# A change to a kernel

A Trainium2 kernel in raw Bass. Each change is traced through the code before it is run; then its result is given, and at the end why.

## The inputs

From the reference program:

~~~python
kernel_name = 'mk_vit_tower_d1_tok_img512_r4_2026e4'
~~~

The reference program's inputs, by name, type and shape:

~~~text
x: float32 [64, 3, 224, 224]
L0_tok_w: float32 [128, 768]
L0_tok_b: float32 [128]
L0_attn_edge_index: int32 [2, 8192]
L0_attn_edge_attr: float32 [8192, 3]
L0_attn_q_w: float32 [128, 128]
L0_attn_q_b: float32 [128]
L0_attn_k_w: float32 [128, 128]
L0_attn_k_b: float32 [128]
L0_attn_v_w: float32 [128, 128]
L0_attn_v_b: float32 [128]
L0_attn_o_w: float32 [128, 128]
L0_attn_o_b: float32 [128]
L0_attn_eb_w: float32 [8, 3]
L0_attn_eb_b: float32 [8]
L0_ffn_gw1: float32 [128, 64]
L0_ffn_gb1: float32 [64]
L0_ffn_gw2: float32 [64, 8]
L0_ffn_gb2: float32 [8]
L0_ffn_we1: float32 [8, 128, 256]
L0_ffn_be1: float32 [8, 256]
L0_ffn_we2: float32 [8, 256, 128]
L0_ffn_be2: float32 [8, 128]
~~~

## The kernel

This version passes the check below. Parts that the changes do not touch are left out, as marked.

~~~python
from contextlib import ExitStack
import concourse.bass as bass
from concourse import mybir
ALU = mybir.AluOpType
ACT = mybir.ActivationFunctionType
F32 = mybir.dt.float32
BF16 = mybir.dt.bfloat16
U32 = mybir.dt.uint32
I32 = mybir.dt.int32
AX_X = mybir.AxisListType.X
P = 128
PATCH = 16
N = 196
HALF = N // 2
D = 128
H = 8
HD = D // H
NE = 8
HID = 256
EPS = 1e-5
RING = 4
LAST_LAG = 8
W2_FROM = 12
CH = 128
NPAIR = NE * (NE - 1) // 2
TO, W_LO, W_HI, XW = 2 * D, 2 * D + 1, 2 * D + 2, 2 * D + 4
HR = 8
XR = 10
WR = 6
WW = 2 * HID + 4
QUAD = 4
JUNK_ROW = float(1 << 20)
NUMBER = float(NE * NE)
STRIP = 32
ROW_BIAS, ROW_MAX, ROW_END = HD, HD + 1, HD + 2
PAIRS = H // 2
T_ORDER = (1, 0, 3, 2)
ROWS, PROJ, TURNED, S1, S2, PV = 0, 1, 2, 3, 5, 7
XBANKS, HBANKS, YBANKS = (0, 2), (3, 4, 5), (6, 7, 1)
class Image:
    def __init__(self, slot, it, lag, count):
        c = slot - lag
        self.ring = c % RING
        self.turn = it + c // RING
        self.ring2, self.turn2 = c % 2, RING // 2 * it + c // 2
        self.n = RING * it + c
        self.live = not isinstance(self.n, int) or 0 <= self.n < count
def wait(eng, sem, value):
    if not isinstance(value, int) or value > 0:
        eng.wait_ge(sem, value)
def freed(eng, *users):
    for img, sem, value in users:
        if img.live:
            wait(eng, sem, value)
            return
def strip(h):
    return h // QUAD, slice(STRIP * (h % QUAD), STRIP * (h % QUAD) + ROW_END)
def vit_block(nc, x, wtok, wqkv, wo, gw1, gw2, wexp, w2, b2, cols, rows, edges, attr, ebw, consts, tri,
              tokens, out):
    NB = x.shape[0]
    NK = x.shape[2]
    NT = NB * N
    TILES = 2 * NB
    SPAN = NT + CH
    SPANS = NPAIR // 2
    NCH = (NT + NPAIR * (CH - 1)) // CH
    EJ = edges.shape[2]
    assert NCH <= P
    with ExitStack() as ctx:
        def sb(name, shape, dt=F32):
            return ctx.enter_context(nc.sbuf_tensor(name, shape, dt))
        def sem(name):
            return ctx.enter_context(nc.semaphore(name))
        ps = ctx.enter_context(nc.psum_tensor("ps", [P, 8, 512], F32))
        xsort = nc.dram_tensor("xsort", ((SPANS + 1) * SPAN, XW), F32, kind="Internal").ap()
        wtok_s = sb("wtok_s", [P, NK, D])
        wqkv_s = sb("wqkv_s", [P, 5, D])
        wo_s = sb("wo_s", [P, D])
        gw1_s = sb("gw1_s", [P, D])
        gw2_s = sb("gw2_s", [P, NE])
        cols_s = sb("cols_s", [P, 6])
        vb_s = sb("vb_s", [HALF, 2, D])
        gb2_s = sb("gb2_s", [HALF, 2, NE])
# ... lines 84 to 89 left out
        plan_in = sb("plan_in", [P, 1 + 2 * NPAIR])
        chunk_row = plan_in[:, 0:1]
        row_steps = plan_in[:, 1:].rearrange("p (a e) -> p a e", a=2)
        lower = sb("lower", [HALF, 2, P], BF16)
        w2_s = sb("w2_s", [P, NPAIR, 2 * HID])
        b2_s = sb("b2_s", [P, NPAIR, 2 * D])
        room1 = sb("room1", [P, max(WR * WW, H * 2 * N)])
        edge_i = room1[:, 0:2 * EJ].bitcast(I32).rearrange("p (a j) -> p a j", a=2)
        edge_f = room1[:, 2 * EJ:4 * EJ].rearrange("p (a j) -> p a j", a=2)
# ... lines 99 to 139 left out
        shift2 = sb("shift2", [HALF, 2])
        room3 = sb("room3", [P, max(RING * 2, XR) * XW])
        xs = room3[0:HALF, 0:RING * 2 * XW].rearrange("p (r c w) -> p r c w", r=RING, c=2)
        xs_cols = sb("xs_cols", [P, N])
# ... lines 144 to 163 left out
        plan = sb("plan", [P, 5, NPAIR])
        limit = sb("limit", [P, NPAIR + 1])
        count_i = sb("count_i", [P, NPAIR], I32)
        chunk = sb("chunk", [P, 8])
        plan_i = sb("plan_i", [1, 2, P], I32)
        filler = sb("filler", [P, XW])
        one_col = sb("one_col", [1, 8])
        xg = room3[:, 0:XR * XW].rearrange("p (r w) -> p r w", r=XR)
        wring = room1[:, 0:WR * WW].rearrange("p (r w) -> p r w", r=WR)
        xg_cols = room2[:, 0:3 * CH].rearrange("p (r n) -> p r n", r=3)
        hid = room2[:, 3 * CH:15 * CH].rearrange("p (r j n) -> p r j n", r=3, j=4)
        ys = patches[:].rearrange("p r k n -> p (r k n)")[:, 0:XR * D].rearrange("p (r d) -> p r d", r=XR)
        c_embed, c_qkv, c_edge, c_misc = sem("c_embed"), sem("c_qkv"), sem("c_edge"), sem("c_misc")
        x_loaded = [sem(f"x_loaded{r}") for r in range(2)]
# ... lines 178 to 181 left out
        embed_done, hrows_done, xncols_done = sem("embed_done"), sem("hrows_done"), sem("xncols_done")
        q_done, k_done, v_done, s1_done, s2_done, pv_done = (
            sem(x) for x in ("q_done", "k_done", "v_done", "s1_done", "s2_done", "pv_done"))
        max_T, sums_T, att_T, o_done, xs_T, gate1_done, gate2_done, rank_done = (
            sem(x) for x in ("max_T", "sums_T", "att_T", "o_done", "xs_T", "gate1_done", "gate2_done", "rank_done"))
# ... lines 187 to 194 left out
            sem(x) for x in ("h2_ready", "stats2_ready", "mv2_ready", "rstd2_ready", "xs_ready"))
        logits_ready, top_ready, top_i_ready, top_f_ready, code_ready, hot_ready = (
            sem(x) for x in ("logits_ready", "top_ready", "top_i_ready", "top_f_ready", "code_ready", "hot_ready"))
        sign_ready, turned_ready, gate_d8_ready, gate_e_ready, gate_step, gate_d_ready, odds_ready, odds_step = (
            sem(x) for x in ("sign_ready", "turned_ready", "gate_d8_ready", "gate_e_ready", "gate_step",
                             "gate_d_ready", "odds_ready", "odds_step"))
        pos_mid = sem("pos_mid")
        w_ready, one_ready = sem("w_ready"), sem("one_ready")
        place_ready, base_mid, base_ready, pos_f_ready, pos_ready = (
            sem(x) for x in ("place_ready", "base_mid", "base_ready", "pos_f_ready", "pos_ready"))
        var_ready, var2_ready, ob_added = sem("var_ready"), sem("var2_ready"), sem("ob_added")
        shift_ready, shift2_ready = sem("shift_ready"), sem("shift2_ready")
        to_ready, tokens_in, steps_in = sem("to_ready"), sem("tokens_in"), sem("steps_in")
        plan_step, chunk_ready, chunk_T, plan_ready, filled = (
            sem(x) for x in ("plan_step", "chunk_ready", "chunk_T", "plan_ready", "filled"))
        w2_in = sem("w2_in")
        xg_loaded = [sem(f"xg_loaded{r}") for r in range(XR)]
        w_loaded = [sem(f"w_loaded{r}") for r in range(WR)]
        y_sent = [sem(f"y_sent{r}") for r in range(XR)]
        y_mid = sem("y_mid")
        xg_T, xg_ready, hid_done, hid_ready, y_done, y_ready = (
            sem(x) for x in ("xg_T", "xg_ready", "hid_done", "hid_ready", "y_done", "y_ready"))
        block = ctx.enter_context(nc.Block())
        def apart(eng, it):
            if not isinstance(it, int):
                eng.sem_inc(gone_on, 1)
        def slots(eng, slot):
            for t in range(NB + LAST_LAG):
                slot(t, 0)
        def place_of(c):
            return 2 * c if 2 * c < NCH else 2 * (c - (NCH + 1) // 2) + 1
        def chunks(one):
            for c in range(NCH):
                one(c)
        def tile_rows(n):
            return h_ring[:, n % HR]
        @block.sync
        def _(sp):
            sp.dma_start(wtok_s[:], wtok).then_inc(c_embed, 16)
            sp.dma_start(cols_s[:], cols).then_inc(c_embed, 16)
            sp.dma_start(patches[:, 0], x[0]).then_inc(x_loaded[0], 16)
            sp.dma_start(ident[:], consts[:, 0:P]).then_inc(c_embed, 16)
            sp.dma_start(wqkv_s[:], wqkv).then_inc(c_qkv, 16)
            sp.dma_start(vb_s[:], rows[0:1, 0:2 * D].to_broadcast([HALF, 2 * D]).rearrange(
                "p (c d) -> p c d", c=2)).then_inc(c_qkv, 16)
            sp.dma_start(wo_s[:], wo).then_inc(c_misc, 16)
# ... lines 241 to 251 left out
            def slot(t, it):
                a = Image(t, it, -1, NB)
                if a.live:
                    wait(sp, embed_done, a.n - 1)
                    apart(sp, it)
                    sp.dma_start(patches[:, a.ring2], x[bass.ds(a.n, 1)].rearrange("o p k n -> p (o k) n")).then_inc(
                        x_loaded[a.ring2], 16)
                if t == 1:
                    sp.wait_ge(memsets, 4)
                    spans = xsort.rearrange("(m r) w -> r m w", r=SPAN)
                    one = filler[:].rearrange("p (o w) -> p o w", o=1)
                    sp.dma_start(spans[0:CH], one.to_broadcast([P, SPANS + 1, XW])).then_inc(filled, 16)
                    sp.dma_start(spans[SPAN - CH:SPAN, 0:SPANS], one.to_broadcast([P, SPANS, XW])).then_inc(filled, 16)
                pair = t - W2_FROM
                if 0 <= pair < NPAIR:
                    sp.dma_start(w2_s[:, pair], w2[pair]).then_inc(w2_in, 16)
                    sp.dma_start(b2_s[:, pair], b2[pair:pair + 1, :].to_broadcast([P, 2 * D])).then_inc(w2_in, 16)
            slots(sp, slot)
            sp.wait_ge(plan_ready, 1)
            for r in range(RING):
                sp.wait_ge(rows_sent[r], 32 * len(range(r, NB, RING)))
            def load(c):
                ring, turn = c % XR, c // XR
                row = sp.value_load(plan_i[0:1, 0, place_of(c):place_of(c) + 1], min_val=0, max_val=SPANS * SPAN)
                wait(sp, y_sent[ring], 16 * turn)
                sp.dma_start(xg[:, ring], xsort[bass.ds(row, CH), :]).then_inc(xg_loaded[ring], 16)
            chunks(load)
            for r in range(XR):
                sp.wait_ge(y_sent[r], 16 * len(range(r, NCH, XR)))
        @block.gpsimd
        def _(pool):
            nc.gpsimd.memset(eb_wide[:], 0.0).then_inc(memsets, 1)
            nc.gpsimd.memset(xs[:, :, :, 2 * D:XW], 0.0).then_inc(memsets, 1)
            nc.gpsimd.memset(filler[:], 0.0).then_inc(memsets, 1)
            pool.wait_ge(memsets, 3)
            nc.gpsimd.memset(filler[:, TO:TO + 1].bitcast(U32), int(JUNK_ROW)).then_inc(memsets, 1)
            nc.gpsimd.memset(rowmax[:], 0.0).then_inc(memsets, 1)
            nc.gpsimd.memset(vaug[:, :, :, :, HD:2 * HD], 1.0).then_inc(memsets, 1)
            nc.gpsimd.memset(power[:], -0.5).then_inc(memsets, 1)
            nc.gpsimd.memset(limit[:], 0.0).then_inc(memsets, 1)
            nc.gpsimd.memset(one_col[:], 0.0).then_inc(memsets, 1)
            nc.gpsimd.memset(plan[:, 3], 1.0).then_inc(memsets, 1)
            pool.wait_ge(memsets, 10)
            pool.wait_ge(tokens_in, 16)
            pool.wait_ge(c_misc, 128)
            def edge_attributes():
                pool.wait_ge(edge_max, 4)
                for c in range(2):
                    pool.indirect_dma_start(attr_s[:, c, :], None, attr, bass.IndirectOffsetOnAxis(
                        ap=last_i[:, c:c + 1], axis=0)).then_inc(attr_in, 16)
            def rsqrt(out_, shift_, mv_, var_, ready, n, it):
                nc.gpsimd.tensor_scalar(shift_, mv_[:, :, 0], -1.0, None, ALU.mult).then_inc(ready[0], 1)
                nc.gpsimd.tensor_scalar(var_, mv_[:, :, 1], EPS, None, ALU.add).then_inc(ready[0], 1)
                pool.wait_ge(ready[0], 2 * (n + 1))
                apart(pool, it)
                nc.gpsimd.tensor_tensor(out_, var_, power[:], ALU.pow).then_inc(ready[1], 1)
                pool.wait_ge(ready[1], n + 1)
                apart(pool, it)
                nc.gpsimd.tensor_tensor(shift_, shift_, out_, ALU.mult).then_inc(ready[2], 1)
            def slot(t, it):
                i0, i1, i6, i7, i8 = (Image(t, it, lag, NB) for lag in (0, 1, 6, 7, 8))
                if t == 2:
                    edge_attributes()
                if i6.live:
                    pool.wait_ge(mv2_ready, 2 * (i6.n + 1))
                    wait(pool, xs_ready, 2 * i6.n)
                    rsqrt(rstd2[:], shift2[:], mv2, var2[:], (var2_ready, rstd2_ready, shift2_ready), i6.n, it)
                if i8.live:
                    pool.wait_ge(pos_ready, i8.n + 1)
                    pool.wait_ge(xs_ready, 2 * (i8.n + 1))
                    pool.wait_ge(to_ready, i8.n + 1)
                    pool.wait_ge(w_ready, 2 * (i8.n + 1))
                    if i8.n == 0:
                        pool.wait_ge(filled, 32)
                    for c in range(2):
                        pool.indirect_dma_start(
                            xsort, bass.IndirectOffsetOnAxis(ap=pos_i[:, i8.ring, c:c + 1], axis=0),
                            xs[:, i8.ring, c, :], None).then_inc(rows_sent[i8.ring], 16)
                if i1.live:
                    pool.wait_ge(xn_ready, 2 * (i1.n + 1))
                    nc.gpsimd.tensor_tensor(tile_rows(i1.n), tile_rows(i1.n), ob_s[:], ALU.add).then_inc(ob_added, 1)
                if i6.live:
                    wait(pool, rows_sent[i6.ring], 32 * i6.turn)
                    nc.gpsimd.tensor_scalar(xs[:, i6.ring, :, TO].bitcast(U32), tokens_s[:], float(N * i6.n), None,
                                            ALU.add).then_inc(to_ready, 1)
                if i0.live:
                    pool.wait_ge(mv_ready, 2 * (i0.n + 1))
                    wait(pool, xn_ready, 2 * i0.n)
                    rsqrt(rstd[:], shift[:], mv, var[:], (var_ready, rstd_ready, shift_ready), i0.n, it)
            slots(pool, slot)
            out_rows = out.rearrange("b n d -> (b n) d")
            def send(c):
                ring = c % XR
                pool.wait_ge(y_ready, c + 1)
                pool.indirect_dma_start(
                    out_rows, bass.IndirectOffsetOnAxis(ap=xg[:, ring, TO:TO + 1].bitcast(U32), axis=0),
                    ys[:, ring, :], None, bounds_check=NT - 1, oob_is_err=False).then_inc(y_sent[ring], 16)
            chunks(send)
        @block.scalar
        def _(act):
            act.dma_start(edge_i, edges).then_inc(c_edge, 16)
            act.dma_start(tok_no, consts[:, P + 2 * NPAIR:P + 2 * NPAIR + N + 1]).then_inc(c_edge, 16)
            act.dma_start(ebw_s[:], ebw[0:1, :].to_broadcast([HALF, 4 * H]).rearrange(
                "p (j h) -> p j h", j=4)).then_inc(c_edge, 16)
            act.wait_ge(c_embed, 48)
            def bias_rows():
                act.wait_ge(bias_T, 1)
                for g in range(2):
                    nc.scalar.activation(k_add[:, g], ps[:, TURNED, g * N:(g + 1) * N], ACT.Identity,
                                         bias=cols_s[:, 3 + g:4 + g]).then_inc(bias_done, 1)
            def normed(img, out_, in_, rstd_, shift_, sems):
                act.wait_ge(sems[0], img.n + 1)
                for c in range(2):
                    nc.scalar.activation(out_(c), in_(c), ACT.Identity, bias=shift_[:, c:c + 1], scale=rstd_[:, c:c + 1]).then_inc(
                                             sems[1], 1)
            def slot(t, it):
                i0, i1, i2, i3, i4, i5, i6, i7, i8 = (Image(t, it, lag, NB) for lag in range(9))
                for s in range(H):
                    if s == 3 and i7.live:
# ... lines 371 to 378 left out
                    if s == 7 and i4.live:
                        act.wait_ge(pv_done, 2 * (i4.n + 1))
                        wait(act, sums_T, i4.n)
                        nc.scalar.activation(sums[:], ps[:, PV, 0:2 * N].rearrange("p (g n) -> p g n", g=2),
# ... lines 383 to 420 left out
                        normed(i6, lambda c: xs[:, i6.ring, c, 0:D], lambda c: xs[:, i6.ring, c, D:2 * D], rstd2, shift2,
                               (shift2_ready, xs_ready))
                    if s % 2 == 0:
                        img, u = (i3, 0) if s == 6 else (i4, s // 2 + 1)
                        if img.live:
                            h = 2 * T_ORDER[u]
                            act.wait_ge(s2_done, PAIRS * img.n + u + 1)
                            wait(act, pv_done, 2 * img.n + h // QUAD - 1)
                            nc.scalar.activation(probs[:, h:h + 2].rearrange("p h c n -> p h (c n)"),
                                                 ps[0:HALF, S2:S2 + 2, 0:2 * N], ACT.Exp,
                                                 scale=float(HD) ** -0.5).then_inc(probs_ready, 1)
            slots(act, slot)
            AHEAD = 4
            def load(c):
                ring = c % WR
                p = act.value_load(plan_i[0:1, 1, place_of(c):place_of(c) + 1], min_val=0, max_val=NPAIR - 1)
                wait(act, hid_done, c - WR + 1)
                wait(act, hid_ready, 4 * (c - WR + 1))
                act.dma_start(wring[:, ring], wexp[bass.ds(p, 1)].rearrange("o p w -> p (o w)")).then_inc(
                    w_loaded[ring], 16)
            def turned(c):
                act.wait_ge(xg_T, c + 1)
                wait(act, hid_done, c - 2)
                nc.scalar.activation(xg_cols[:, c % 3], ps[:, XBANKS[c % 2], 0:CH], ACT.Copy).then_inc(xg_ready, 1)
            def gelu(c):
                r3, ring = c % 3, c % WR
                wait(act, y_done, c - 2)
                act.wait_ge(hid_done, c + 1)
                for j in range(4):
                    nc.scalar.activation(hid[:, r3, j], ps[:, HBANKS[r3], j * CH:(j + 1) * CH], ACT.Gelu,
                                         bias=wring[:, ring, 2 * HID + j:2 * HID + j + 1]).then_inc(hid_ready, 1)
                if c + 2 < NCH:
                    turned(c + 2)
                if c + AHEAD < NCH:
                    load(c + AHEAD)
            act.wait_ge(memsets, 10)
            nc.scalar.activation(one_col[:], one_col[:], ACT.Gelu).then_inc(one_ready, 1)
            act.wait_ge(plan_ready, 1)
            act.wait_ge(pv_done, 2 * NB)
            for c in range(AHEAD):
                load(c)
            turned(0)
            turned(1)
            chunks(gelu)
        @block.vector
        def _(dve):
            v = nc.vector
            dve.wait_ge(c_edge, 48)
            v.tensor_copy(edge_f, edge_i).then_inc(edge_step, 1)
            v.tensor_copy(tok_no16, tok_no[:, 0:N]).then_inc(edge_step, 1)
            v.memset(edge_last16, 0.0).then_inc(edge_step, 1)
            dve.wait_ge(edge_step, 3)
            for j in range(2):
                v.tensor_scalar(edge_ok[:, j], edge_f[:, j], 0.0, None, ALU.is_ge).then_inc(edge_step, 1)
            dve.wait_ge(edge_step, 5)
            for j in range(2):
                v.scalar_tensor_tensor(edge_ok[:, 2 + j], edge_f[:, j], float(N), edge_ok[:, j],
                                       ALU.is_lt, ALU.mult).then_inc(edge_step, 1)
            dve.wait_ge(edge_step, 7)
# ... lines 480 to 482 left out
            dve.wait_ge(edge_step, 9)
            def edge_hits(first, end):
                for j in range(first, end, 2):
                    before = 9 + 2 * j
                    for a in range(2):
                        if j:
                            dve.wait_ge(edge_step, before - 1 + a)
                        v.tensor_scalar(edge_hit[:, a], tok_no16, edge_f[:, 1, j + a:j + a + 1],
                                        edge_key[:, j + a:j + a + 1], ALU.is_equal, ALU.mult).then_inc(edge_step, 1)
                    for a in range(2):
                        dve.wait_ge(edge_step, before + 1 + a)
                        v.tensor_tensor(edge_last16[:, a], edge_last16[:, a], edge_hit[:, a],
                                        ALU.max).then_inc(edge_step, 1)
            def edge_end():
                es = 9 + 2 * EJ
                dve.wait_ge(edge_step, es)
                v.tensor_tensor(edge_hit[:, 0], edge_last16[:, 0], edge_last16[:, 1], ALU.max).then_inc(edge_step, 1)
                dve.wait_ge(edge_step, es + 1)
                v.tensor_scalar(edge_last, edge_hit[:, 0], 0.0, tok_no[:, N:N + 1], ALU.is_gt, ALU.mult).then_inc(
                    edge_step, 1)
                dve.wait_ge(edge_step, es + 2)
                v.tensor_tensor(edge_last, edge_last, edge_hit[:, 0], ALU.add).then_inc(edge_T, 1)
# ... lines 505 to 507 left out
            def norm_stats(rows_, ready, s_):
                for c in range(2):
                    v.bn_stats(s_[:, c], rows_[:, c]).then_inc(ready, 1)
            def norm_aggr(img, sems, s_, m_):
                dve.wait_ge(sems[0], 2 * (img.n + 1))
                for c in range(2):
                    v.bn_aggr(m_[:, c], s_[:, c]).then_inc(sems[1], 1)
            def column_bias():
# ... lines 516 to 524 left out
                for c in range(2):
                    for j in range(3):
                        v.scalar_tensor_tensor(eb[:, c], ebw_s[:, j], attr_s[:, c, j:j + 1],
                                               ebw_s[:, 3] if j == 0 else eb[:, c], ALU.mult, ALU.add).then_inc(
                                                   edge_max, 1)
                        dve.wait_ge(edge_max, 5 + 4 * c + j)
                    v.tensor_scalar(eb[:, c], eb[:, c], last[:, 1, c:c + 1], None, ALU.mult).then_inc(edge_max, 1)
                dve.wait_ge(bias_done, 2)
                first_k = kside[:, 0].rearrange("p g n -> p (g n)")
                v.tensor_tensor(first_k, ps[:, TURNED, 0:2 * N], first_k, ALU.add).then_inc(bias_done, 1)
            def slot(t, it):
                i0, i1, i2, i3, i4, i5, i6, i7, i8 = (Image(t, it, lag, NB) for lag in range(9))
                if t == 1:
                    edge_hits(EJ // 4, EJ // 2)
# ... lines 539 to 542 left out
                for s in range(H):
                    if s == 0 and i3.live:
                        dve.wait_ge(v_done, i3.n + 1)
                        if i7.live:
                            dve.wait_ge(gate2_done, i7.n + 1)
                        wait(dve, pv_done, 2 * (i3.n - 3))
                        v.tensor_tensor(vaug[:, i3.ring, :, :, 0:HD], ps[0:HALF, PROJ, 0:2 * D].rearrange(
                            "p (c h d) -> p c h d", c=2, h=H), vb_s[:].rearrange("p c (h d) -> p c h d", h=H),
# ... lines 551 to 559 left out
                    if s == 1 and i7.live:
# ... lines 561 to 563 left out
                        v.tensor_tensor(gate_e[:], top[:, i7.ring], top[:, i7.ring, :, 0:1].to_broadcast([HALF, 2, NE]),
                                        ALU.subtract).then_inc(gate_d8_ready, 1)
                    if s == 1 and i8.live:
                        n, pair_w = i8.n, xs[:, i8.ring]
                        dve.wait_ge(odds_ready, n + 1)
                        v.tensor_scalar(odds1[:], odds[:], 1.0, None, ALU.add).then_inc(odds_step, 1)
                        dve.wait_ge(odds_step, n + 1)
                        v.reciprocal(pair_w[:, :, W_LO], odds1[:]).then_inc(w_ready, 1)
# ... lines 572 to 577 left out
                    if s == 2 and i7.live:
                        dve.wait_ge(top_i_ready, 2 * (i7.n + 1))
                        v.tensor_scalar(top_f[:], top_i[:, :, 0:2], NUMBER, None, ALU.add).then_inc(top_f_ready, 1)
                    if s == 2 and i5.live:
                        dve.wait_ge(rden_ready, i5.n + 1)
# ... lines 583 to 595 left out
                    if s == 4 and i3.live:
                        dve.wait_ge(max_T, i3.n + 1)
                        q = qside[:, i3.ring].rearrange("p g n -> p (g n)")
                        v.tensor_tensor(q, q, ps[:, ROWS, 0:2 * N], ALU.subtract).then_inc(max_taken, 1)
                    if s == 5 and i1.live:
                        dve.wait_ge(k_done, i1.n + 1)
                        wait(dve, s2_done, PAIRS * (i1.n - 3))
                        if t == 1:
                            for g in range(2):
                                v.tensor_scalar(kside[:, i1.ring, g], ps[:, PROJ, g * N:(g + 1) * N],
                                                cols_s[:, 3 + g:4 + g], None, ALU.add).then_inc(k_ready, 1)
                        else:
                            v.tensor_tensor(kside[:, i1.ring].rearrange("p g n -> p (g n)"), ps[:, PROJ, 0:2 * N],
                                            k_add[:].rearrange("p g n -> p (g n)"), ALU.add).then_inc(k_ready, 2)
# ... lines 610 to 621 left out
                    if s == 6 and i5.live:
                        dve.wait_ge(o_done, i5.n + 1)
                        dve.wait_ge(ob_added, i5.n + 1)
                        wait(dve, rows_sent[i5.ring], 32 * i5.turn)
                        v.tensor_tensor(xs[:, i5.ring, :, D:2 * D], ps[0:HALF, TURNED, 0:2 * D].rearrange(
                            "p (c d) -> p c d", c=2), tile_rows(i5.n), ALU.add).then_inc(h2_ready, 1)
# ... lines 628 to 642 left out
                    if s % 2 == 0:
                        img, p = (i3, 3) if s == 0 else (i2, s // 2 - 1)
                        if img.live:
                            dve.wait_ge(s1_done, PAIRS * img.n + p + 1)
# ... lines 647 to 650 left out
                    if s == 7 and i7.live:
# ... lines 652 to 663 left out
                        dve.wait_ge(pos_f_ready, n + 1)
                        wait(dve, rows_sent[i7.ring], 32 * i7.turn)
                        v.scalar_tensor_tensor(pos_i[:, i7.ring], pos[:], -1.0, pos[:], ALU.mult, ALU.max).then_inc(
                            pos_ready, 1)
                        dve.wait_ge(turned_ready, n + 1)
                        v.scalar_tensor_tensor(gate_d[:], gate_e[:, :, 1], -1.0, turned_rec[:], ALU.add,
                                               ALU.mult).then_inc(gate_d_ready, 1)
            slots(dve, slot)
            steps = [0]
            def step(ins):
                steps[0] += 1
                ins.then_inc(plan_step, 1)
                dve.wait_ge(plan_step, steps[0])
            fin = base[:, NB % RING, 0]
            dve.wait_ge(base_ready, NB + 1)
            dve.wait_ge(memsets, 10)
            dve.wait_ge(steps_in, 16)
            count, rounded, ends, ones, hits = (plan[:, i] for i in range(5))
            expert, start, lim, off, row, last_pair, origin, way = (chunk[:, i:i + 1] for i in range(8))
            step(v.tensor_tensor(count, fin, first_row[:], ALU.subtract))
            step(v.tensor_scalar(limit[:, 0:NPAIR], count, -float(CH), 0.0, ALU.add, ALU.max))
            step(v.tensor_scalar(count, count, float(CH - 1), None, ALU.add))
            step(v.tensor_copy(count_i[:], count))
            step(v.tensor_scalar(count_i[:], count_i[:], 7, 7, ALU.logical_shift_right, ALU.logical_shift_left))
            step(v.tensor_copy(rounded, count_i[:]))
            step(v.tensor_tensor_scan(ends, ones, rounded, 0.0, ALU.mult, ALU.add))
            step(v.scalar_tensor_tensor(hits, ends, chunk_row, ones, ALU.is_le, ALU.mult, accum_out=expert))
            step(v.scalar_tensor_tensor(hits, ends, chunk_row, rounded, ALU.is_le, ALU.mult, accum_out=start))
            step(v.tensor_tensor(count, limit[:, 1:NPAIR + 1], limit[:, 0:NPAIR], ALU.subtract))
            step(v.scalar_tensor_tensor(hits, ends, chunk_row, count, ALU.is_le, ALU.mult, accum_out=lim))
            step(v.tensor_tensor(lim, lim, limit[:, 0:1], ALU.add))
            step(v.tensor_tensor(off, chunk_row, start, ALU.subtract))
            step(v.tensor_tensor(off, off, lim, ALU.min))
            step(v.scalar_tensor_tensor(hits, ends, chunk_row, row_steps[:, 0], ALU.is_le, ALU.mult, accum_out=origin))
            step(v.scalar_tensor_tensor(hits, ends, chunk_row, row_steps[:, 1], ALU.is_le, ALU.mult, accum_out=way))
            step(v.scalar_tensor_tensor(off, way, 1.0, off, ALU.add, ALU.mult))
            step(v.tensor_tensor(row, off, origin, ALU.add))
            v.tensor_scalar(last_pair, expert, float(NPAIR - 1), None, ALU.min).then_inc(chunk_ready, 1)
            dve.wait_ge(chunk_T, 1)
            v.tensor_copy(plan_i[:], ps[0:1, PROJ, 0:2 * P].rearrange("p (a c) -> p a c", a=2)).then_inc(plan_ready, 1)
            def based(c):
                ring, turn = c % XR, c // XR
                p = dve.value_load(plan_i[0:1, 1, place_of(c):place_of(c) + 1], min_val=0, max_val=NPAIR - 1)
                dve.wait_ge(xg_loaded[ring], 16 * (turn + 1))
                wait(dve, y_sent[ring], 16 * turn)
                b2_p = b2_s[:, bass.ds(p, 1), :].rearrange("p o d -> p (o d)")
                v.scalar_tensor_tensor(ys[:, ring], b2_p[:, 0:D], xg[:, ring, W_LO:W_LO + 1], xg[:, ring, D:2 * D],
                                       ALU.mult, ALU.add).then_inc(y_mid, 1)
                dve.wait_ge(y_mid, 3 * c + 1 - (c > 0))
                v.scalar_tensor_tensor(ys[:, ring], b2_p[:, D:2 * D], xg[:, ring, W_HI:W_HI + 1], ys[:, ring],
                                       ALU.mult, ALU.add).then_inc(y_mid, 1)
            def weighted(c):
                r3, ring = c % 3, c % XR
                dve.wait_ge(y_done, c + 1)
                v.scalar_tensor_tensor(ys[:, ring], ps[:, YBANKS[r3], 0:D], xg[:, ring, W_LO:W_LO + 1], ys[:, ring],
                                       ALU.mult, ALU.add).then_inc(y_mid, 1)
                dve.wait_ge(y_mid, 3 * (c + 1) + 2 * (c + 1 < NCH))
                v.scalar_tensor_tensor(ys[:, ring], ps[:, YBANKS[r3], D:2 * D], xg[:, ring, W_HI:W_HI + 1], ys[:, ring],
                                       ALU.mult, ALU.add).then_inc(y_ready, 1)
            def all_three(c):
                if c + 1 < NCH:
                    based(c + 1)
                weighted(c)
            dve.wait_ge(plan_ready, 1)
            dve.wait_ge(w2_in, 32 * NPAIR)
            based(0)
            chunks(all_three)
        @block.tensor
        def _(pe):
# ... lines 733 to 747 left out
            def embed(img, part):
                if part == 0:
                    pe.wait_ge(x_loaded[img.ring2], 16 * (img.turn2 + 1))
                for k in range(part * NK // 2, (part + 1) * NK // 2):
                    last_ = mm(ps[:, ROWS, 0:N], wtok_s[:, k], patches[:, img.ring2, k], start=(k == 0),
                               stop=(k == NK - 1))
                if part == 1:
                    last_.then_inc(embed_done, 1)
            def attend(img, g):
                pe.wait_ge(probs_ready, PAIRS * img.n + 2 * (g + 1))
                if g == 0:
                    pe.wait_ge(v_ready, img.n + 1)
                    wait(pe, sums_ready, img.n)
                for c in range(2):
                    for j in range(QUAD):
                        h = QUAD * g + j
                        last_ = mm(ps[2 * HD * j:2 * HD * (j + 1), PV, g * N:(g + 1) * N], vaug[:, img.ring, c, h],
                                   probs[:, h, c], start=(c == 0), stop=(c == 1))
                last_.then_inc(pv_done, 1)
            def slot(t, it):
                ahead, i0, i1, i2, i3, i4, i5, i6, i7, i8 = (Image(t, it, lag, NB) for lag in range(-1, 9))
                def scores(s):
                    rows_, p = (i3, 3) if s == 0 else (i2, s // 2 - 1)
                    turned_, u = (i3, 0) if s == 6 else (i4, s // 2 + 1)
                    if rows_.live:
                        wait(pe, max_ready, PAIRS * rows_.n + p)
# ... lines 774 to 910 left out
            def chunk_turn():
                pe.wait_ge(chunk_ready, 1)
                pe.wait_ge(plan_step, 18)
                for i, col in enumerate((4, 5)):
                    last_ = tr(ps[0:1, PROJ, i * P:(i + 1) * P], chunk[:, col:col + 1], ident[:])
                last_.then_inc(chunk_T, 1)
            def turn_x(c):
                ring, turn = c % XR, c // XR
                pe.wait_ge(xg_loaded[ring], 16 * (turn + 1))
                tr(ps[:, XBANKS[c % 2], 0:CH], xg[:, ring, 0:D], ident[:]).then_inc(xg_T, 1)
            def hidden(c):
                r3, ring, turn = c % 3, c % WR, c // WR
                pe.wait_ge(xg_ready, c + 1)
                pe.wait_ge(w_loaded[ring], 16 * (turn + 1))
                for j in range(4):
                    last_ = mm(ps[:, HBANKS[r3], j * CH:(j + 1) * CH], wring[:, ring, j * P:(j + 1) * P],
                               xg_cols[:, r3], start=True, stop=True)
                last_.then_inc(hid_done, 1)
            def outputs(c):
                r3 = c % 3
                p = pe.value_load(plan_i[0:1, 1, place_of(c):place_of(c) + 1], min_val=0, max_val=NPAIR - 1)
                wait(pe, y_ready, c - 2)
                pe.wait_ge(hid_ready, 4 * (c + 1))
                for e in range(2):
                    for j in range(2):
                        last_ = mm(ps[:, YBANKS[r3], e * D:(e + 1) * D], hid[:, r3, 2 * e + j],
                                   w2_s[:, bass.ds(p, 1), (2 * e + j) * D:(2 * e + j + 1) * D].rearrange(
                                       "p o d -> p (o d)"), start=(j == 0), stop=(j == 1))
                last_.then_inc(y_done, 1)
            def all_three(c):
                if c + 2 < NCH:
                    turn_x(c + 2)
                if c + 1 < NCH:
                    hidden(c + 1)
                outputs(c)
            chunk_turn()
            pe.wait_ge(w2_in, 32 * NPAIR)
            turn_x(0)
            turn_x(1)
            hidden(0)
            chunks(all_three)
def kernel(**inputs):
# ... lines 953 to 964 left out
    def in_strips(w):
        wide = np.zeros((H, STRIP) + w.shape[1:], f32)
        wide[:, 0:HD] = w.reshape((H, HD) + w.shape[1:])
        return wide.reshape((2, P) + w.shape[1:])
    def bias_strips(b, row):
        wide = in_strips(b).reshape(H, STRIP)
        wide[:, row] = 1.0
        return wide.reshape(2, P)
    wqkv = np.concatenate([in_strips(a["L0_attn_q_w"]), in_strips(a["L0_attn_k_w"]), a["L0_attn_v_w"][None]]).transpose(
        2, 0, 1)
    gh = a["L0_ffn_gw1"].shape[1]
# ... lines 976 to 983 left out
    b1 = a["L0_ffn_be1"].reshape(NE, 2, P).transpose(0, 2, 1)
    wexp = np.stack([np.concatenate([a["L0_ffn_we1"][i], a["L0_ffn_we1"][j], b1[i], b1[j]], axis=1) for i, j in pairs])
    w2 = np.stack([np.concatenate([w2[i], w2[j]], axis=1) for i, j in pairs])
    b2 = np.stack([np.concatenate([a["L0_ffn_be2"][i], a["L0_ffn_be2"][j]]) for i, j in pairs])
    cols = np.stack([a["L0_tok_b"], *bias_strips(a["L0_attn_q_b"], ROW_BIAS), *bias_strips(a["L0_attn_k_b"], ROW_MAX),
                     gb1], axis=1)
    rows = np.concatenate([a["L0_attn_v_b"]] * 2 + [a["L0_ffn_gb2"]] * 2 + [a["L0_attn_o_b"]] * 2)[None]
    ne = a["L0_attn_edge_index"].shape[1]
    edges = a["L0_attn_edge_index"].reshape(2, P, ne // P).transpose(1, 0, 2)
    attr = np.zeros((ne, 4), f32)
    attr[:, 0:3] = a["L0_attn_edge_attr"]
    ebw = np.concatenate([a["L0_attn_eb_w"].T.reshape(-1), a["L0_attn_eb_b"]])[None]
    span = nb * N + CH
    first = [e // 2 * span if e % 2 == 0 else -(e // 2 * span + span - 1) for e in range(NPAIR)]
    lowest = [e // 2 * span + e % 2 * (span - CH) for e in range(NPAIR + 1)]
    way = [1 - 2 * (e % 2) for e in range(NPAIR + 1)]
    every = lambda r: np.broadcast_to(np.asarray(r, f32)[None], (P, len(r)))
    consts = np.concatenate(
        [np.eye(P, dtype=f32), every([(NUMBER + i) * (NUMBER + j) for i, j in pairs]), every(first), every(range(N)),
         (np.arange(P, dtype=f32) * (ne // P))[:, None], (np.arange(P, dtype=f32) * CH)[:, None],
         every(np.diff(lowest)), every(np.diff(way))], axis=1)
    import ml_dtypes
# ... lines 1006 to 1009 left out
    for name, v in (("x", x), ("wtok", wtok), ("wqkv", wqkv), ("wo", a["L0_attn_o_w"].T), ("gw1", gw1), ("gw2", gw2),
                    ("wexp", wexp), ("w2", w2), ("b2", b2), ("cols", cols), ("rows", rows), ("edges", edges),
                    ("attr", attr), ("ebw", ebw), ("consts", consts), ("tri", tri), ("tokens", tokens)):
        v = np.ascontiguousarray(v)
        arrays[name + "_in"] = v
        args.append(nc.dram_tensor(name + "_in", v.shape, mybir.dt.from_np(v.dtype), kind="ExternalInput").ap())
    out = nc.dram_tensor("h_out", (nb, N, D), F32, kind="ExternalOutput").ap()
# ... lines 1017 to 1020 left out
~~~

## The check

Each version is built for the chip and then run in the instruction-level simulator with its race detector on. The run must end, and the outputs must be finite and agree with the reference within bounds. A version can fail by a data race, a semaphore race, a deadlock, NaN or inf, wrong values, a read of memory that it has not written, or a refusal by the build. The simulator fills memory that was never written with NaN and refuses most reads of bytes that still belong to an earlier tile.

## Change 1, to the kernel above

~~~diff
--- before.py
+++ after.py
@@ -65,7 +65,7 @@
     SPANS = NPAIR // 2
     NCH = (NT + NPAIR * (CH - 1)) // CH
     EJ = edges.shape[2]
-    assert NCH <= P
+    assert NCH - NPAIR <= P
     with ExitStack() as ctx:
         def sb(name, shape, dt=F32):
             return ctx.enter_context(nc.sbuf_tensor(name, shape, dt))
@@ -207,7 +207,7 @@
         to_ready, tokens_in, steps_in = sem("to_ready"), sem("tokens_in"), sem("steps_in")
         plan_step, chunk_ready, chunk_T, plan_ready, filled = (
             sem(x) for x in ("plan_step", "chunk_ready", "chunk_T", "plan_ready", "filled"))
-        w2_in = sem("w2_in")
+        w2_in, sends_issued = sem("w2_in"), sem("sends_issued")
         xg_loaded = [sem(f"xg_loaded{r}") for r in range(XR)]
         w_loaded = [sem(f"w_loaded{r}") for r in range(WR)]
         y_sent = [sem(f"y_sent{r}") for r in range(XR)]
@@ -222,7 +222,8 @@
             for t in range(NB + LAST_LAG):
                 slot(t, 0)
         def place_of(c):
-            return 2 * c if 2 * c < NCH else 2 * (c - (NCH + 1) // 2) + 1
+            c, late = c - NPAIR, NCH - NPAIR
+            return 2 * c if 2 * c < late else 2 * (c - (late + 1) // 2) + 1
         def chunks(one):
             for c in range(NCH):
                 one(c)
@@ -267,14 +268,23 @@
                     sp.dma_start(w2_s[:, pair], w2[pair]).then_inc(w2_in, 16)
                     sp.dma_start(b2_s[:, pair], b2[pair:pair + 1, :].to_broadcast([P, 2 * D])).then_inc(w2_in, 16)
             slots(sp, slot)
-            sp.wait_ge(plan_ready, 1)
+            sp.wait_ge(pv_done, 2 * NB)
+            for c in range(WR):
+                sp.dma_start(wring[:, c], wexp[c]).then_inc(w_loaded[c], 16)
             for r in range(RING):
                 sp.wait_ge(rows_sent[r], 32 * len(range(r, NB, RING)))
             def load(c):
                 ring, turn = c % XR, c // XR
-                row = sp.value_load(plan_i[0:1, 0, place_of(c):place_of(c) + 1], min_val=0, max_val=SPANS * SPAN)
-                wait(sp, y_sent[ring], 16 * turn)
-                sp.dma_start(xg[:, ring], xsort[bass.ds(row, CH), :]).then_inc(xg_loaded[ring], 16)
+                if c == NPAIR:
+                    sp.wait_ge(plan_ready, 1)
+                if c < NPAIR:
+                    first = c // 2 * SPAN + c % 2 * (SPAN - CH)
+                    wait(sp, y_sent[ring], 16 * turn)
+                    sp.dma_start(xg[:, ring], xsort[first:first + CH, :]).then_inc(xg_loaded[ring], 16)
+                else:
+                    row = sp.value_load(plan_i[0:1, 0, place_of(c):place_of(c) + 1], min_val=0, max_val=SPANS * SPAN)
+                    wait(sp, y_sent[ring], 16 * turn)
+                    sp.dma_start(xg[:, ring], xsort[bass.ds(row, CH), :]).then_inc(xg_loaded[ring], 16)
             chunks(load)
             for r in range(XR):
                 sp.wait_ge(y_sent[r], 16 * len(range(r, NCH, XR)))
@@ -339,9 +349,13 @@
                     wait(pool, xn_ready, 2 * i0.n)
                     rsqrt(rstd[:], shift[:], mv, var[:], (var_ready, rstd_ready, shift_ready), i0.n, it)
             slots(pool, slot)
+            pool.sem_inc(sends_issued, 1)
             out_rows = out.rearrange("b n d -> (b n) d")
             def send(c):
                 ring = c % XR
+                if c == NPAIR:
+                    for r in range(XR):
+                        pool.wait_ge(y_sent[r], 16 * len(range(r, NPAIR, XR)))
                 pool.wait_ge(y_ready, c + 1)
                 pool.indirect_dma_start(
                     out_rows, bass.IndirectOffsetOnAxis(ap=xg[:, ring, TO:TO + 1].bitcast(U32), axis=0),
@@ -433,11 +447,18 @@
             AHEAD = 4
             def load(c):
                 ring = c % WR
-                p = act.value_load(plan_i[0:1, 1, place_of(c):place_of(c) + 1], min_val=0, max_val=NPAIR - 1)
-                wait(act, hid_done, c - WR + 1)
-                wait(act, hid_ready, 4 * (c - WR + 1))
-                act.dma_start(wring[:, ring], wexp[bass.ds(p, 1)].rearrange("o p w -> p (o w)")).then_inc(
-                    w_loaded[ring], 16)
+                if c == NPAIR:
+                    act.wait_ge(plan_ready, 1)
+                if c < NPAIR:
+                    wait(act, hid_done, c - WR + 1)
+                    wait(act, hid_ready, 4 * (c - WR + 1))
+                    act.dma_start(wring[:, ring], wexp[c]).then_inc(w_loaded[ring], 16)
+                else:
+                    p = act.value_load(plan_i[0:1, 1, place_of(c):place_of(c) + 1], min_val=0, max_val=NPAIR - 1)
+                    wait(act, hid_done, c - WR + 1)
+                    wait(act, hid_ready, 4 * (c - WR + 1))
+                    act.dma_start(wring[:, ring], wexp[bass.ds(p, 1)].rearrange("o p w -> p (o w)")).then_inc(
+                        w_loaded[ring], 16)
             def turned(c):
                 act.wait_ge(xg_T, c + 1)
                 wait(act, hid_done, c - 2)
@@ -451,14 +472,10 @@
                                          bias=wring[:, ring, 2 * HID + j:2 * HID + j + 1]).then_inc(hid_ready, 1)
                 if c + 2 < NCH:
                     turned(c + 2)
-                if c + AHEAD < NCH:
+                if WR <= c + AHEAD < NCH:
                     load(c + AHEAD)
             act.wait_ge(memsets, 10)
             nc.scalar.activation(one_col[:], one_col[:], ACT.Gelu).then_inc(one_ready, 1)
-            act.wait_ge(plan_ready, 1)
-            act.wait_ge(pv_done, 2 * NB)
-            for c in range(AHEAD):
-                load(c)
             turned(0)
             turned(1)
             chunks(gelu)
@@ -678,11 +695,12 @@
             dve.wait_ge(base_ready, NB + 1)
             dve.wait_ge(memsets, 10)
             dve.wait_ge(steps_in, 16)
+            dve.wait_ge(sends_issued, 1)
             count, rounded, ends, ones, hits = (plan[:, i] for i in range(5))
             expert, start, lim, off, row, last_pair, origin, way = (chunk[:, i:i + 1] for i in range(8))
             step(v.tensor_tensor(count, fin, first_row[:], ALU.subtract))
             step(v.tensor_scalar(limit[:, 0:NPAIR], count, -float(CH), 0.0, ALU.add, ALU.max))
-            step(v.tensor_scalar(count, count, float(CH - 1), None, ALU.add))
+            step(v.tensor_scalar(count, limit[:, 0:NPAIR], float(CH - 1), None, ALU.add))
             step(v.tensor_copy(count_i[:], count))
             step(v.tensor_scalar(count_i[:], count_i[:], 7, 7, ALU.logical_shift_right, ALU.logical_shift_left))
             step(v.tensor_copy(rounded, count_i[:]))
@@ -692,7 +710,7 @@
             step(v.tensor_tensor(count, limit[:, 1:NPAIR + 1], limit[:, 0:NPAIR], ALU.subtract))
             step(v.scalar_tensor_tensor(hits, ends, chunk_row, count, ALU.is_le, ALU.mult, accum_out=lim))
             step(v.tensor_tensor(lim, lim, limit[:, 0:1], ALU.add))
-            step(v.tensor_tensor(off, chunk_row, start, ALU.subtract))
+            step(v.scalar_tensor_tensor(off, chunk_row, float(CH), start, ALU.add, ALU.subtract))
             step(v.tensor_tensor(off, off, lim, ALU.min))
             step(v.scalar_tensor_tensor(hits, ends, chunk_row, row_steps[:, 0], ALU.is_le, ALU.mult, accum_out=origin))
             step(v.scalar_tensor_tensor(hits, ends, chunk_row, row_steps[:, 1], ALU.is_le, ALU.mult, accum_out=way))
@@ -703,10 +721,13 @@
             v.tensor_copy(plan_i[:], ps[0:1, PROJ, 0:2 * P].rearrange("p (a c) -> p a c", a=2)).then_inc(plan_ready, 1)
             def based(c):
                 ring, turn = c % XR, c // XR
-                p = dve.value_load(plan_i[0:1, 1, place_of(c):place_of(c) + 1], min_val=0, max_val=NPAIR - 1)
+                if c < NPAIR:
+                    b2_p = b2_s[:, c]
+                else:
+                    p = dve.value_load(plan_i[0:1, 1, place_of(c):place_of(c) + 1], min_val=0, max_val=NPAIR - 1)
+                    b2_p = b2_s[:, bass.ds(p, 1), :].rearrange("p o d -> p (o d)")
                 dve.wait_ge(xg_loaded[ring], 16 * (turn + 1))
                 wait(dve, y_sent[ring], 16 * turn)
-                b2_p = b2_s[:, bass.ds(p, 1), :].rearrange("p o d -> p (o d)")
                 v.scalar_tensor_tensor(ys[:, ring], b2_p[:, 0:D], xg[:, ring, W_LO:W_LO + 1], xg[:, ring, D:2 * D],
                                        ALU.mult, ALU.add).then_inc(y_mid, 1)
                 dve.wait_ge(y_mid, 3 * c + 1 - (c > 0))
@@ -928,7 +949,10 @@
                 last_.then_inc(hid_done, 1)
             def outputs(c):
                 r3 = c % 3
-                p = pe.value_load(plan_i[0:1, 1, place_of(c):place_of(c) + 1], min_val=0, max_val=NPAIR - 1)
+                if c == 2:
+                    pe.wait_ge(plan_ready, 1)
+                p = c if c < NPAIR else pe.value_load(plan_i[0:1, 1, place_of(c):place_of(c) + 1], min_val=0,
+                                                      max_val=NPAIR - 1)
                 wait(pe, y_ready, c - 2)
                 pe.wait_ge(hid_ready, 4 * (c + 1))
                 for e in range(2):
~~~

### Trace

1. Hunks in order.
- Assert: bounds `NCH - NPAIR`.
- Semaphores: new `sends_issued`.
- `place_of`: subtracts 28 and permutes `NCH-28` places.
- sync: waits `pv_done`, fills `wring` slots 0 to 5, loads `xg` for c<28 from static rows, and meets `plan_ready` only at c=28.
- gpsimd: increments `sends_issued`; waits for all `y_sent` at c=28.
- scalar: static `wexp[c]` for c<28, `plan_ready` at 28, and the initial loads with their `plan_ready` and `pv_done` waits removed.
- vector: waits `sends_issued`; `count` comes from `limit`; `off` gains CH; `b2_s[:, c]` is static.
- tensor: static p, and `plan_ready` at c=2 before PSUM bank 1 is used.

2. How large is NB? `w2_in` must reach `32 * NPAIR`, and the loads run at t = 12 to 39 inside `range(NB + LAST_LAG)`. So NB is at least 32. At NB=32, NT=6272, NCH=(6272+3556)//128=76 and late=48. At NB=64, NCH=125 and late=97. Both meet the assert.

3. Does `place_of` cover every late place once? With late=48, c=28 gives 0, c=51 gives 46, c=52 gives 2*(24-24)+1=1 and c=75 gives 47. With late=97, c-28=48 gives 96 and 49 gives 1. It is a permutation. Every remaining call has c>=28, because each static branch avoids it.

4. Plan arithmetic. `limit = max(count-128, 0)`, then `limit+127` is rounded down to 128s.
- count 0 or 128: 127 rounds to 0, so no late chunk.
- count 130: 129 rounds to 128, one late chunk. Its `off` is (chunk_row+128)-start = 128, and the min with lim=2 gives rows 2..129. Static rows 0..127 plus these cover all.
- count 400: limit 272, rounded 384, three chunks, offsets 128, 256 and min(384,272)=272, ending at 399.

Pairs with rounded 0 have `ends` equal to their predecessor's and are skipped by `is_le`. The scan, `start` and `lim` sums use the new rounded consistently. `count` is overwritten at step 10, after its last use.

5. Is NCH-28 enough places? k nonempty pairs need at most floor((NT-k)/128). At NT=6272=49*128 that is 48 for k from 1 to 28; at 12544 it is 97. Both match. An unused place has expert=28, lim=0, off=0, origin=14*SPAN and way=0, so it reads the last filler span, in bounds of the `(SPANS + 1) * SPAN` rows.

6. Do static rows match the layout? c=0: row 0. c=1: SPAN-CH. c=27: 13*SPAN+SPAN-CH. These equal `lowest[e]`. Unscattered rows there hold filler: `spans[0:CH]` and `spans[SPAN - CH:SPAN, 0:SPANS]` are written, and the first scatter waits `filled` 32. An even pair's rows stay below NT = SPAN-CH, so they never enter the odd pair's last 128. No unwritten row is read.

7. Step count: pe waits `plan_step` 18. Counting the `step` calls: six through `rounded`, scan 7, hits 8 and 9, count 10, lim 11 and 12, off 13 and 14, origin 15, way 16, off 17, row 18. Still 18. The replacement at 13 has [P,1] fp32 SBUF tensors and an immediate; it is legal on VectorE. Its input `start` is settled by the wait inside `step`, and `chunk_row` by `dve.wait_ge(steps_in, 16)`.

8. Can the early `xg` load hit `xs` still in use? Both alias `room3`. SP waits every `rows_sent[r]` at 32*len(range(r,NB,4)), the full completion of both scatters of each image. Pool issued these after `pos_ready`, `xs_ready`, `to_ready` and `w_ready`. The transpose, the gates and the statistics that read `xs` feed `pos_ready`. Some of those lines are left out, but the printed waits chain through them.

9. Can the early `wring` load hit `probs` in `room1`? The printed late user of that room is `attend`, whose last increment brings `pv_done` to 2*NB; SP waits for it. The alias declarations in lines 99 to 139 are left out; the ACT loads used to wait for the plan too, so a late alias there could not be excluded from print. The size `max(WR * WW, H * 2 * N)` points to probs, and the edge arrays, also in `room1`, are needed early.

10. Load handoff. SP does c=0..5. ACT's `WR <= c + AHEAD` makes gelu(2) call load(6), the first: ring 0, hid_done>=1, hid_ready>=4. `w_loaded[0]` was met at 16 by hidden(0) before hid_done 1, so the second increment follows the first wait. load(28) comes from gelu(24) and waits `plan_ready` before its `value_load`; later loads follow in order. `wexp[c]` is [P, WW], as is `wring[:, ring]`.

11. Removed ACT waits: is `turned(0)` free to write `xg_cols` in `room2`? It waits `xg_T` 1. PE still runs `chunk_turn()` first, with `chunk_ready` and `plan_step` 18, so all DVE slot work precedes. DVE also waited `sends_issued`, and xg_loaded[0] implies the scatters. ACT's own slots are earlier on its FIFO, and PE waited for their `xncols_ready` before `xg_T`. The order holds.

12. PSUM banks. turn_x(0) and (1) write banks 0 and 2 after `chunk_ready`; hidden(0) writes bank 3 after ACT's `xg_ready`. outputs(0) and (1) use 6 and 7, after `hid_ready`. outputs(2) uses YBANKS[2]=1, which DVE reads for `plan_i`; the new `if c == 2: pe.wait_ge(plan_ready, 1)` closes it. turn_x and hidden never use bank 1.

13. Readers of `plan_i`: SP waits at c=28, ACT at load(28), PE at c=2, DVE before `based(0)`. All precede their first `value_load`. Static `b2_s[:, c]` and `w2_s` follow `w2_in` 896 on both engines.

14. Two scatters writing the same `out` row? A shifted last chunk overlaps only the previous one. Static against late: pool at c=28 waits `y_sent`, r=0: 48, r=7: 48, r=8: 32, exactly the sends issued (c = 8, 18). Late neighbours: place 2i+1 and 2i+2 lie 24-1=23 turns apart at NB=32, more than XR=10. SP's reload waits `y_sent` of the turn ten earlier, so the older send has landed before the newer `xg` exists. The Trainium skill's DMA page says queue order gives nothing and the completion semaphore does; here the semaphore carries it.

15. Cycles? `sends_issued` depends on pool slots, which need only slot work of others. `plan_ready` depends on DVE steps and PE's `chunk_turn`, neither of which waits on a chunk. Pool's c=28 wait needs only sends 0..27; the last of them also need SP's loads 28 and 29 and ACT's load(28), since DVE and PE run ahead, and these loads wait only for `plan_ready` and older chunks. SP's load(28) comes after `y_sent[8]` 32. Nothing closes a ring. `pool.sem_inc` is a sequencer increment that does not show the last scatters complete, but no data rests on it alone: scatters are covered by `rows_sent`.

16. Weighing. The arithmetic, the `plan_i` reads, bank 1 and the duplicate rows all close. The riskiest new access is the early SP write of `wring` over `room1`, closed by `sp.wait_ge(pv_done, 2 * NB)`; next is `xg` over `xs`, closed by the full `rows_sent` waits. Remaining doubt lies in unseen aliases. The forecast is a pass.

Verdict before the run: it passes the check (chance of passing: 85 in 100).

### Result

The version passed the check. It also gave the right result on a Trainium2 chip.

## Why change 1 passed

A near version failed with a data race:

~~~text
PsumBankConflict: PSUM bank conflict (core 0): PE WRITE(ps) and the earlier DVE READ(ps) both use PSUM bank 1, partitions 0-31, and nothing orders them: the earlier instruction is DVE instruction #2927 and engine PE is only synchronized with DVE instructions through #2926.
Prior Instruction I-15911 : DVE TensorCopy wait:S[chunk_T]>=1 out=[dt.int32@plan_i_set:[[256, 1], [1, 256]]] in=[dt.float32@ps_set+512:[[4096, 1], [1, 256]]]  update:S[plan_ready]++1
[cut]
~~~

From that version to this one:

~~~diff
--- before.py
+++ after.py
@@ -950,5 +950,5 @@
             def outputs(c):
                 r3 = c % 3
-                if c == NPAIR:
+                if c == 2:
                     pe.wait_ge(plan_ready, 1)
                 p = c if c < NPAIR else pe.value_load(plan_i[0:1, 1, place_of(c):place_of(c) + 1], min_val=0,
~~~

The easiest break is PSUM bank 1. `plan_i` is copied by DVE from `ps[0:1, PROJ, ...]` with `PROJ` = 1, and `YBANKS` = (6, 7, 1) sends the matmuls of `outputs(2)` to the same bank.

In the passing kernel before the change, ACT waited `plan_ready` before `turned(0)`, and SP before its first load. PE's `xg_ready` and `xg_loaded` waits therefore carried that order. The change removes both early waits. `chunk_ready` and `plan_step` 18 order PE only up to the instructions before the copy. `outputs(2)` has no `y_ready` wait either, since c - 2 = 0. The line `if c == 2: pe.wait_ge(plan_ready, 1)` restores the order.

The near version waited only at `c == NPAIR`, which is 28. Its message names a PE write and the DVE TensorCopy that reads `ps` and updates `plan_ready`, in bank 1, partitions 0-31, with PE synchronized only through #2926 while the copy is #2927. The chunk index is not printed, but `outputs(2)` is the first chunk write to bank 1.

The rule comes from the message and the Trainium skill's PSUM page: two engines on one bank and 32-partition quadrant need an order, even for different addresses. The passing version also gave the right result on the chip.

The trace in hindsight. Step 12 decided it: it pairs `YBANKS[2]=1` with the DVE read for `plan_i` and names the wait at `c == 2`.

The recounts hold: 76 chunks and 48 late places at NB=32, 125 and 97 at NB=64, 18 plan steps, `w2_in` 896, and 23 turns between late neighbours.

Step 16 ranks the early `wring` and `xg` loads as riskiest and lists bank 1 only among the closed places, yet the near version failed at bank 1. Steps 8 and 9 rest partly on left-out lines, the readers of `xs` and the aliases in `room1`. The pass shows no conflict there in this run, and the unseen lines remain unread.

To carry over. When a kernel-wide wait is moved later, list every PSUM bank that the waited instruction reads, and find the first trip of the bank rotation in which another engine writes that bank. The wait, or something else that restores the order, must stand before that trip, even where the first use of the loaded value comes much later.
